# A change to a kernel

A Trainium2 kernel in Tile for eight cores. Each change is traced through the code before it is run; then its result is given, and at the end why.

## The reference

~~~python
import numpy as np
import jax
import jax.numpy as jnp
def _softmax(x, axis=-1):
    return jax.nn.softmax(x, axis=axis)
def _gelu(x):
    return jax.nn.gelu(x, approximate=True)
def _silu(x):
    return jax.nn.silu(x)
def _sigmoid(x):
    return jax.nn.sigmoid(x)
def _layernorm(x, axis=-1, eps=1e-05):
    m = jnp.mean(x, axis=axis, keepdims=True)
    v = jnp.var(x, axis=axis, keepdims=True)
    return (x - m) / jnp.sqrt(v + eps)
def _scatter_add(tgt, idx, src, axis=0):
    return tgt.at[idx].add(src)
def _segment_sum(src, seg, n):
    return jax.ops.segment_sum(src, seg, n)
kernel_name = 'mk_prb_d1_jaxref_r8_b68d18'
def setup_float32(seed: int=0):
    np.random.seed(seed)
    _w = jnp.asarray
    def _L0_attn_setup():
        import jax, jax.numpy as jnp
        import numpy as np
        INV_SQRT_M = 1.0 / np.sqrt(256.0).astype(np.float32)
        def _kernel_features(x, random_matrix):
            x_proj = jnp.einsum('bhsd,dm->bhsm', x, random_matrix)
            return (jax.nn.elu(x_proj) + 1.0) * INV_SQRT_M
        key = jax.random.key(0)
        ks = jax.random.split(key, 7)
        B, S, D, H, M = (4, 512, 128, 16, 32)
        hd = D // H
        std = 1.0 / np.sqrt(D)
        return {'x': jax.random.normal(ks[0], (B, S, D), jnp.float32), 'Wq': jax.random.normal(ks[1], (D, D), jnp.float32) * std, 'bq': jnp.zeros((D,), jnp.float32), 'Wk': jax.random.normal(ks[2], (D, D), jnp.float32) * std, 'bk': jnp.zeros((D,), jnp.float32), 'Wv': jax.random.normal(ks[3], (D, D), jnp.float32) * std, 'bv': jnp.zeros((D,), jnp.float32), 'Wo': jax.random.normal(ks[4], (D, D), jnp.float32) * std, 'bo': jnp.zeros((D,), jnp.float32), 'random_matrix': jax.random.normal(ks[5], (hd, M), jnp.float32)}
    _L0_attn_in = _L0_attn_setup()
    def _L0_ffn_setup():
        import jax, jax.numpy as jnp
        import numpy as np
        D = 128
        H = 512
        O = 128
        E = 8
        K = 2
        key = jax.random.key(0)
        ks = jax.random.split(key, 8)
        B, S = (2, 256)
        x = jax.random.normal(ks[0], (B, S, D), dtype=jnp.float32)
        s = 0.02
        Wr = jax.random.normal(ks[1], (D, E), dtype=jnp.float32) * s
        br = jnp.zeros((E,), dtype=jnp.float32)
        W1 = jax.random.normal(ks[2], (E, D, H), dtype=jnp.float32) * s
        b1 = jnp.zeros((E, H), dtype=jnp.float32)
        W2 = jax.random.normal(ks[3], (E, H, O), dtype=jnp.float32) * s
        b2 = jnp.zeros((E, O), dtype=jnp.float32)
        return {'x': x, 'Wr': Wr, 'br': br, 'W1': W1, 'b1': b1, 'W2': W2, 'b2': b2}
    _L0_ffn_in = _L0_ffn_setup()
    _d = {'L0_attn_x': _L0_attn_in['x'], 'L0_attn_Wq': _L0_attn_in['Wq'], 'L0_attn_bq': _L0_attn_in['bq'], 'L0_attn_Wk': _L0_attn_in['Wk'], 'L0_attn_bk': _L0_attn_in['bk'], 'L0_attn_Wv': _L0_attn_in['Wv'], 'L0_attn_bv': _L0_attn_in['bv'], 'L0_attn_Wo': _L0_attn_in['Wo'], 'L0_attn_bo': _L0_attn_in['bo'], 'L0_attn_random_matrix': _L0_attn_in['random_matrix'], 'L0_ffn_Wr': _L0_ffn_in['Wr'], 'L0_ffn_br': _L0_ffn_in['br'], 'L0_ffn_W1': _L0_ffn_in['W1'], 'L0_ffn_b1': _L0_ffn_in['b1'], 'L0_ffn_W2': _L0_ffn_in['W2'], 'L0_ffn_b2': _L0_ffn_in['b2']}
    _x0 = _d['L0_attn_x']
    _d['L0_attn_x'] = jax.random.normal(jax.random.fold_in(jax.random.key(0), 1), (16, 256, 128), dtype=_x0.dtype)
    del _x0
    return _d
def reference_float32(L0_attn_x, L0_attn_Wq, L0_attn_bq, L0_attn_Wk, L0_attn_bk, L0_attn_Wv, L0_attn_bv, L0_attn_Wo, L0_attn_bo, L0_attn_random_matrix, L0_ffn_Wr, L0_ffn_br, L0_ffn_W1, L0_ffn_b1, L0_ffn_W2, L0_ffn_b2):
    def _L0_attn_ref(x, Wq, bq, Wk, bk, Wv, bv, Wo, bo, random_matrix):
        import jax, jax.numpy as jnp
        import numpy as np
        INV_SQRT_M = 1.0 / np.sqrt(256.0).astype(np.float32)
        def _kernel_features(x, random_matrix):
            x_proj = jnp.einsum('bhsd,dm->bhsm', x, random_matrix)
            return (jax.nn.elu(x_proj) + 1.0) * INV_SQRT_M
        B, S, D = x.shape
        hd, M = random_matrix.shape
        H = D // hd
        q = (x @ Wq + bq).reshape(B, S, H, hd).transpose(0, 2, 1, 3)
        k = (x @ Wk + bk).reshape(B, S, H, hd).transpose(0, 2, 1, 3)
        v = (x @ Wv + bv).reshape(B, S, H, hd).transpose(0, 2, 1, 3)
        q_prime = _kernel_features(q, random_matrix)
        k_prime = _kernel_features(k, random_matrix)
        kv = jnp.einsum('bhsm,bhsd->bhmd', k_prime, v)
        k_sum = k_prime.sum(axis=2)
        out = jnp.einsum('bhsm,bhmd->bhsd', q_prime, kv)
        normalizer = jnp.einsum('bhsm,bhm->bhs', q_prime, k_sum)[..., None]
        normalizer = jnp.maximum(normalizer, 1e-06)
        out = out / normalizer
        out = out.transpose(0, 2, 1, 3).reshape(B, S, D)
        return out @ Wo + bo
    def _L0_ffn_ref(x, Wr, br, W1, b1, W2, b2):
        import jax, jax.numpy as jnp
        import numpy as np
        D = 128
        H = 512
        O = 128
        E = 8
        K = 2
        B, S, _ = x.shape
        T = B * S
        xf = x.reshape(T, D)
        logits = xf @ Wr + br
        topk_logits, topk_idx = jax.lax.top_k(logits, K)
        gates = jax.nn.softmax(topk_logits, axis=1)
        dense_gates = jnp.zeros((T, E), dtype=logits.dtype).at[jnp.arange(T)[:, None], topk_idx].set(gates)
        h = jax.nn.relu(jnp.einsum('td,edh->teh', xf, W1) + b1)
        y = jnp.einsum('teh,eho->teo', h, W2) + b2
        out = jnp.einsum('te,teo->to', dense_gates, y)
        return out.reshape(B, S, O)
    x = L0_attn_x
    xn = _layernorm(x, axis=-1)
    x = x + _L0_attn_ref(xn, L0_attn_Wq, L0_attn_bq, L0_attn_Wk, L0_attn_bk, L0_attn_Wv, L0_attn_bv, L0_attn_Wo, L0_attn_bo, L0_attn_random_matrix) + _L0_ffn_ref(xn, L0_ffn_Wr, L0_ffn_br, L0_ffn_W1, L0_ffn_b1, L0_ffn_W2, L0_ffn_b2)
    return x
_drawn_inputs = setup_float32
def setup_float32(seed=0):
    import zlib
    import numpy as np
    out = dict(_drawn_inputs(seed))
    spreads = {'L0_attn_bq': (0.0, 2.0),
     'L0_attn_bk': (0.0, 2.0),
     'L0_attn_bv': (0.0, 0.1),
     'L0_attn_bo': (0.0, 0.1),
     'L0_ffn_br': (0.0, 0.1),
     'L0_ffn_b1': (0.0, 0.382),
     'L0_ffn_b2': (0.0, 0.1)}
    factors = {'L0_attn_Wq': 3.366}
    for name, (base, spread) in spreads.items():
        noise = np.random.default_rng([zlib.crc32(name.encode()), seed]).standard_normal(out[name].shape)
        drawn = base * np.exp(spread * noise) if base else spread * noise
        out[name] = jnp.asarray(drawn.astype(out[name].dtype))
    for name, factor in factors.items():
        out[name] = (out[name] * factor).astype(out[name].dtype)
    return out
def setup_inputs():
    return {k: jnp.asarray(v).astype(jnp.bfloat16) for k, v in setup_float32(0).items()}
def reference(**inputs):
    out = reference_float32(**{k: v.astype(jnp.float32) for k, v in inputs.items()})
    return jax.tree.map(lambda v: v.astype(jnp.bfloat16), out)
~~~

## The kernel

This version passes the check below.

~~~python
import concourse.bass as bass
import concourse.tile as tile
from concourse import mybir
from concourse.libnrt import (
    PhysicalAddress,
    get_dma_mask_from_physical,
    logical_to_physical_core_id,
)
from concourse.kernels.custom_comms.operand import DstId, remote_transfer
ACT = mybir.ActivationFunctionType
OP = mybir.AluOpType
BF = mybir.dt.bfloat16
F32 = mybir.dt.float32
U16 = mybir.dt.uint16
POOL = mybir.EngineType.Pool
ENG = mybir.EngineType
E = 8
def input_shard_spec():
    return {"L0_attn_x": (("core_a", "core_b", "hbm"), None, None)}
def kernel(tc, ins, outs):
    nc = tc.nc
    x = ins["L0_attn_x"]
    out = outs[0]
    W1, W2 = ins["L0_ffn_W1"], ins["L0_ffn_W2"]
    b1, b2 = ins["L0_ffn_b1"], ins["L0_ffn_b2"]
    with (
        tc.sbuf_pool(name="const", bufs=1) as cp,
        tc.sbuf_pool(name="work", bufs=1) as wp,
        tc.sbuf_pool(name="hbuf", bufs=4) as hp,
        tc.psum_pool(name="big", bufs=3) as pb,
        tc.psum_pool(name="acc", bufs=1) as pa,
        tc.manual_schedule(engines={ENG.PE, ENG.Activation, ENG.DVE, ENG.Pool, ENG.SP}),
    ):
        def psum():
            return pb.tile([128, 2, 512], F32, name="big")
        def apsum():
            return pa.tile([128, 2, 512], F32, name="acc")
        R = ins["L0_attn_random_matrix"]
        x_sb = wp.tile([128, 2, 2, 128], BF, name="x_sb")
        wq = cp.tile([128, 128], BF, name="wq")
        wk = cp.tile([128, 128], BF, name="wk")
        rrep = cp.tile([128, 32], BF, name="rrep")
        wrv = cp.tile([128, 136], BF, name="wrv")
        wrvb = cp.tile([128, 136], BF, name="wrvb")
        w1 = cp.tile([128, E, 512], BF, name="w1")
        w1b = cp.tile([128, E, 512], BF, name="w1b")
        w2 = cp.tile([128, E, 4, 128], BF, name="w2")
        wo = cp.tile([128, 128], BF, name="wo")
        b2x = cp.tile([128, 128], BF, name="b2x")
        def load_w1(e0, n):
            es = slice(e0, e0 + n)
            nc.sync.dma_start(out=w1[0:127, es, :], in_=W1[es, 0:127, :].rearrange("e d h -> d e h"))
            nc.sync.dma_start(out=w1b[:, es, :], in_=W1[es, 127, :].partition_broadcast(128))
        def load_w2(e0, n):
            es = slice(e0, e0 + n)
            nc.sync.dma_start(out=w2[:, es], in_=W2[es].rearrange("e (p c) o -> p e c o", c=4))
        nc.sync.dma_start(out=x_sb[:], in_=x.rearrange("b (p i) d -> p b i d", i=2))
        nc.scalar.dma_start(out=rrep[:], in_=R[:, :].partition_broadcast(16))
        nc.scalar.dma_start(out=wk[:], in_=ins["L0_attn_Wk"][:, :])
        nc.scalar.preload_act_table_set("natural_log_exp_and_others")
        nc.sync.dma_start(out=wq[:], in_=ins["L0_attn_Wq"][:, :])
        nc.sync.dma_start(out=wrv[0:127, 0:8], in_=ins["L0_ffn_Wr"][0:127, :])
        nc.sync.dma_start(out=wrvb[:, 0:8], in_=ins["L0_ffn_Wr"][127, :].partition_broadcast(128))
        nc.sync.dma_start(out=wrv[0:127, 8:136], in_=ins["L0_attn_Wv"][0:127, :])
        nc.sync.dma_start(out=wrvb[:, 8:136], in_=ins["L0_attn_Wv"][127, :].partition_broadcast(128))
        load_w1(0, 2)
        load_w1(2, 2)
        load_w2(0, 4)
        load_w1(4, 4)
        load_w2(4, 4)
        ident = cp.tile([128, 128], BF, name="ident")
        nc.gpsimd.memset(ident[:], 1.0)
        nc.gpsimd.affine_select(out=ident[:], in_=ident[:], compare_op=OP.is_equal, fill=0.0, base=0, pattern=[[-1, 128]], channel_multiplier=1)
        wt = [cp.tile([128, 128], BF, name=f"wt{n}") for n in range(2)]
        nc.gpsimd.dma_start(out=wt[0][:, 127:128], in_=ins["L0_attn_bk"].rearrange("(p o) -> p o", o=1))
        smat = cp.tile([128, 128], BF, name="smat")
        nc.gpsimd.affine_select(out=smat[:], in_=ident[:], compare_op=OP.is_ge, fill=-1.0, base=126, pattern=[[0, 128]], channel_multiplier=-1)
        e127 = cp.tile([128, 1], F32, name="e127")
        epst = cp.tile([128, 1], F32, name="epst")
        neg1 = cp.tile([128, 1], F32, name="neg1")
        nc.gpsimd.memset(epst[:], 1e-5)
        nc.gpsimd.tensor_copy(e127[:], ident[:, 127:128])
        nc.gpsimd.memset(neg1[:], -1.0)
        bd = cp.tile([128, 16, 32], BF, name="bd")
        nc.gpsimd.affine_select(out=bd[:], in_=rrep[:].unsqueeze(1).broadcast_to([128, 16, 32]), compare_op=OP.is_ge, fill=0.0, base=0, pattern=[[-8, 16], [0, 32]], channel_multiplier=1)
        nc.gpsimd.affine_select(out=bd[:], in_=bd[:], compare_op=OP.is_ge, fill=0.0, base=7, pattern=[[8, 16], [0, 32]], channel_multiplier=-1)
        nc.gpsimd.dma_start(out=wt[1][:, 127:128], in_=ins["L0_attn_bq"].rearrange("(p o) -> p o", o=1))
        nc.gpsimd.dma_start(out=wrv[127:128, 0:8], in_=ins["L0_ffn_br"][None, :])
        nc.gpsimd.dma_start(out=wrv[127:128, 8:136], in_=ins["L0_attn_bv"][None, :])
        nc.gpsimd.dma_start(out=w1[127:128, :, :], in_=b1[:, :][None])
        iota8 = cp.tile([128, 8], U16, name="iota8")
        nc.gpsimd.iota(iota8[:], pattern=[[1, 8]], base=0, channel_multiplier=0, allow_small_or_imprecise_dtypes=True)
        hm4 = cp.tile([128, 4], BF, name="hm4")
        nc.gpsimd.memset(hm4[:], 1.0)
        nc.gpsimd.affine_select(out=hm4[:], in_=hm4[:], compare_op=OP.is_ge, fill=0.0, base=0, pattern=[[-32, 4]], channel_multiplier=1)
        nc.gpsimd.affine_select(out=hm4[:], in_=hm4[:], compare_op=OP.is_ge, fill=0.0, base=31, pattern=[[32, 4]], channel_multiplier=-1)
        nc.vector.memset(b2x[:], 0.0)
        gext = wp.tile([128, 4, 128], BF, name="gext")
        nc.vector.memset(gext[:], 0.0)
        nc.vector.memset(gext[:, :, 8:9], 1.0)
        xn = wp.tile([128, 4, 128], BF, name="xn")
        nc.vector.memset(xn[:, :, 127:128], 1.0)
        vext = wp.tile([128, 4, 16, 9], BF, name="vext")
        nc.vector.memset(vext[:, :, :, 8:9], 1.0)
        every = [wp.tile([128, 8, 256], BF, name=f"every{b}") for b in range(2)]
        xf = x_sb[:].rearrange("p b i d -> p (b i) d")
        st = wp.tile([128, 4, 6], F32, name="st")
        mv = wp.tile([128, 4, 2], F32, name="mv")
        rs = wp.tile([128, 4], F32, name="rs")
        xT = wp.tile([128, 512], BF, name="xT")
        def fold_t(n, w):
            pt = psum()
            nc.tensor.matmul(pt[:, 0, 0:128], lhsT=w[:], rhs=smat[:], start=True, stop=True)
            nc.scalar.copy(wt[n][:, 0:127], pt[:, 0, 0:127])
        def fold_m(n):
            pf = psum()
            nc.tensor.matmul(pf[:, 0, :], lhsT=wt[n][:], rhs=bd[:].rearrange("p h m -> p (h m)"), start=True, stop=True)
            f = cp.tile([128, 512], BF, name=f"wf{n}")
            nc.scalar.activation(f[:], pf[:, 0, :], ACT.Identity, bias=e127[:])
            return f
        def stats(b):
            for t in (2 * b, 2 * b + 1):
                nc.vector.bn_stats(out=st[:, t, :], in_=xf[:, t, :])
            for t in (2 * b, 2 * b + 1):
                nc.vector.bn_aggr(out=mv[:, t, :], in_=st[:, t, :])
            sl = slice(2 * b, 2 * b + 2)
            nc.scalar.activation(rs[:, sl], mv[:, sl, 1], ACT.Ln, bias=epst[:])
            nc.scalar.activation(rs[:, sl], rs[:, sl], ACT.Exp, scale=-0.5)
        def normalize(b):
            for t in (2 * b, 2 * b + 1):
                nc.vector.tensor_scalar(out=xn[:, t, 0:127], in0=xf[:, t, 0:127], scalar1=mv[:, t, 0:1], scalar2=rs[:, t : t + 1], op0=OP.subtract, op1=OP.mult)
            pt = apsum()
            ptb = pt[:].bitcast(BF)
            for i in range(2):
                nc.tensor.transpose(out=ptb[:, 0, i * 128 : i * 128 + 128], in_=xn[:, 2 * b + i, :], identity=ident[:])
            nc.vector.tensor_copy(xT[:, b * 256 : b * 256 + 256], ptb[:, 0, 0:256])
        stats(0)
        stats(1)
        fold_t(0, wk)
        normalize(0)
        fold_t(1, wq)
        wkf = fold_m(0)
        normalize(1)
        nc.vector.tensor_sub(wrv[0:127, :], wrv[0:127, :], wrvb[0:127, :])
        pl = apsum()
        for t in range(4):
            nc.tensor.matmul(pl[:, 0, t * 8 : t * 8 + 8], lhsT=xT[:, t * 128 : t * 128 + 128], rhs=wrv[:, 0:8], start=True, stop=True)
        lg = pl[:, 0, 0:32].rearrange("p (t e) -> p t e", e=8)
        mx = wp.tile([128, 4, 8], F32, name="mx")
        mi = wp.tile([128, 4, 8], U16, name="mi")
        for t in range(4):
            nc.vector.max(out=mx[:, t, :], in_=lg[:, t, :])
        g12 = wp.tile([128, 4, 2], F32, name="g12")
        dd = wp.tile([128, 4], F32, name="dd")
        nc.vector.tensor_sub(dd[:], mx[:, :, 1], mx[:, :, 0])
        nc.scalar.activation(dd[:], dd[:], ACT.Exp)
        wqf = fold_m(1)
        for t in range(4):
            nc.vector.max_index(out=mi[:, t, :], in_max=mx[:, t, :], in_values=lg[:, t, :])
        dp = wp.tile([128, 4], F32, name="dp")
        nc.vector.tensor_scalar(out=dp[:], in0=dd[:], scalar1=1.0, scalar2=None, op0=OP.add)
        nc.vector.reciprocal(g12[:, :, 0], dp[:])
        nc.vector.tensor_mul(g12[:, :, 1], g12[:, :, 0], dd[:])
        gm = wp.tile([128, 4, 2, 8], F32, name="gm")
        nc.vector.tensor_tensor(out=gm[:], in0=iota8[:].unsqueeze(1).unsqueeze(1).broadcast_to([128, 4, 2, 8]), in1=mi[:, :, 0:2].unsqueeze(3).broadcast_to([128, 4, 2, 8]), op=OP.is_equal)
        nc.vector.tensor_tensor(out=gm[:], in0=gm[:], in1=g12[:].unsqueeze(3).broadcast_to([128, 4, 2, 8]), op=OP.mult)
        nc.vector.tensor_add(gext[:, :, 0:8], gm[:, :, 0, :], gm[:, :, 1, :])
        kp = wp.tile([128, 4, 512], BF, name="kp")
        qp = wp.tile([128, 4, 512], BF, name="qp")
        def phi(dst, src):
            e = hp.tile([128, 2, 512], BF, name="e")
            nc.scalar.activation(e[:], src, ACT.Exp, bias=neg1[:])
            nc.vector.scalar_tensor_tensor(out=dst, in0=e[:], scalar=1.0, in1=src, op0=OP.min, op1=OP.max)
        def kproj(b):
            pk = psum()
            for i in range(2):
                t = 2 * b + i
                nc.tensor.matmul(pk[:, i, :], lhsT=xT[:, t * 128 : t * 128 + 128], rhs=wkf[:], start=True, stop=True)
            phi(kp[:, 2 * b : 2 * b + 2, :], pk[:])
        def qproj(gg):
            pq = psum()
            for j in range(2):
                g = 2 * gg + j
                nc.tensor.matmul(pq[:, j, :], lhsT=wqf[:, g * 128 : g * 128 + 128], rhs=xT[:], start=True, stop=True)
            phi(qp[:, 2 * gg : 2 * gg + 2, :], pq[:])
        kproj(0)
        kproj(1)
        pv = psum()
        for t in range(4):
            nc.tensor.matmul(pv[:, 0, t * 128 : t * 128 + 128], lhsT=xT[:, t * 128 : t * 128 + 128], rhs=wrv[:, 8:136], start=True, stop=True)
        nc.scalar.copy(vext[:, :, :, 0:8], pv[:, 0, :].rearrange("p (t h d) -> p t h d", t=4, d=8))
        pt = apsum()
        ptb = pt[:].bitcast(BF)
        for t in range(4):
            nc.tensor.transpose(out=ptb[:, 0, t * 128 : t * 128 + 128], in_=gext[:, t, :], identity=ident[:])
        gT = wp.tile([128, 512], BF, name="gT")
        nc.vector.tensor_copy(gT[:], ptb[:, 0, 0:512])
        G1 = wp.tile([128, E, 256], BF, name="G1")
        gdram = nc.dram_tensor("gdram", [8, 256], BF)
        nc.sync.dma_start(out=gdram[:, :], in_=gT[0:8, 256:512])
        nc.sync.dma_start(out=G1[:], in_=gdram[:, :].partition_broadcast(128))
        nc.sync.dma_start(out=wo[:], in_=ins["L0_attn_Wo"][:, :])
        nc.sync.dma_start(out=b2x[0:8, :], in_=b2[:, :])
        nc.sync.dma_start(out=b2x[8:9, :], in_=ins["L0_attn_bo"][None, :])
        xg = wp.tile([128, 2, E, 256], BF, name="xg")
        ND = 8
        diag = wp.tile([128, 2, ND, 128], BF, name="diag")
        def make_diag(e):
            nc.gpsimd.affine_select(
                out=diag[:, :, e, :],
                in_=gext[:, 0:2, e : e + 1].broadcast_to([128, 2, 128]),
                compare_op=OP.is_equal, fill=0.0, base=0, pattern=[[0, 2], [-1, 128]], channel_multiplier=1,
            )
        def xg_diag(e0, n, on_act, pool=psum):
            pg = pool()
            pgv = pg[:].rearrange("p a (c t) -> p (a c) t", c=2)
            for j in range(n):
                for i in range(2):
                    nc.tensor.matmul(pgv[:, j, i * 128 : i * 128 + 128], lhsT=xn[:, i, :], rhs=diag[:, i, e0 + j, :], start=True, stop=True)
            if on_act:
                nc.scalar.copy(xg[:, 0, e0 : e0 + n, :], pgv[:, 0:n, :])
            else:
                nc.vector.tensor_copy(xg[:, 0, e0 : e0 + n, :], pgv[:, 0:n, :])
        def w1sub(eng, e):
            eng.tensor_sub(w1[0:127, e, :], w1[0:127, e, :], w1b[0:127, e, :])
        w1sub(nc.vector, 0)
        w1sub(nc.vector, 1)
        for e in range(4):
            make_diag(e)
        w1sub(nc.gpsimd, 2)
        w1sub(nc.gpsimd, 3)
        for e in range(4, 8):
            make_diag(e)
        for e in range(4, 8):
            w1sub(nc.gpsimd, e)
        for b in range(2):
            nc.gpsimd.memset(every[b][:], 0.0)
        accs = {}
        w1v = w1[:].rearrange("p e (h c) -> p e h c", c=4)
        def up(b, e, on_act):
            ph = psum()
            phv = ph[:].rearrange("p a (c t) -> p (a c) t", c=2)
            src = xg[:, b, e, :] if on_act or b == 0 else xT[:, 256:512]
            for c in range(4):
                nc.tensor.matmul(phv[:, c, :], lhsT=w1v[:, e, :, c], rhs=src, start=True, stop=True)
            h = hp.tile([128, 4, 256], BF, name="h")
            if on_act:
                nc.scalar.activation(h[:], phv[:], ACT.Relu)
            elif b == 0:
                nc.vector.tensor_scalar(out=h[:], in0=phv[:], scalar1=0.0, scalar2=None, op0=OP.max)
            else:
                nc.vector.scalar_tensor_tensor(out=h[:], in0=phv[:], scalar=0.0, in1=G1[:, e, :].unsqueeze(1).broadcast_to([128, 4, 256]), op0=OP.max, op1=OP.mult)
            return h
        def down(b, e, h, i, first=False, last=False):
            for c in range(4):
                nc.tensor.matmul(accs[b][:, i, 0:128], lhsT=h[:, c, i * 128 : i * 128 + 128], rhs=w2[:, e, c, :], start=(first and c == 0), stop=(last and c == 3))
        def new_acc(b):
            accs[b] = pa.tile([128, 2, 512], F32, name="acc")
        def bias(b):
            for i in range(2):
                t = 2 * b + i
                nc.tensor.matmul(accs[b][:, i, 0:128], lhsT=gT[:, t * 128 : t * 128 + 128], rhs=b2x[:], start=False, stop=False)
        def gate_x(b, e0, n):
            nc.vector.tensor_tensor(
                out=xg[:, b, e0 : e0 + n, :],
                in0=G1[:, e0 : e0 + n, :],
                in1=xT[:, b * 256 : b * 256 + 256].unsqueeze(1).broadcast_to([128, n, 256]),
                op=OP.mult,
            )
        vf = vext[:].rearrange("p t h d -> p t (h d)")
        kvm = wp.tile([128, 8, 4, 9], BF, name="kvm")
        kvf = kvm[:].rearrange("p n h d -> p n (h d)")
        def kv():
            pkv = psum()
            for b in range(2):
                for g in range(4):
                    o = (b * 4 + g) * 36
                    for i in range(2):
                        t = 2 * b + i
                        nc.tensor.matmul(pkv[:, 0, o : o + 36], lhsT=kp[:, t, g * 128 : g * 128 + 128], rhs=vf[:, t, g * 36 : g * 36 + 36], start=(i == 0), stop=(i == 1))
            nc.vector.tensor_tensor(
                out=kvm[:],
                in0=pkv[:, 0, 0:288].rearrange("p (n h d) -> p n h d", n=8, d=9),
                in1=hm4[:].unsqueeze(1).unsqueeze(3).broadcast_to([128, 8, 4, 9]),
                op=OP.mult,
            )
        aT = wp.tile([128, 512], BF, name="aT")
        ans = {}
        def attn_num(b):
            pat = psum()
            for i in range(2):
                t = 2 * b + i
                for g in range(4):
                    nc.tensor.matmul(pat[:, i, g * 36 : g * 36 + 36], lhsT=qp[:, g, t * 128 : t * 128 + 128], rhs=kvf[:, b * 4 + g, :], start=True, stop=True)
            pav = pat[:, :, 0:144].rearrange("p i (h d) -> p i h d", d=9)
            nm = wp.tile([128, 2, 16], F32, name=f"nm{b}")
            nc.vector.tensor_scalar(out=nm[:], in0=pav[:, :, :, 8], scalar1=256e-6, scalar2=None, op0=OP.max)
            nc.vector.reciprocal(nm[:], nm[:])
            an = wp.tile([128, 2, 16, 8], BF, name=f"an{b}")
            nc.vector.tensor_tensor(out=an[:], in0=pav[:, :, :, 0:8], in1=nm[:].unsqueeze(3).broadcast_to([128, 2, 16, 8]), op=OP.mult)
            ans[b] = an
        def attn_T(b):
            an = ans[b]
            pt = psum()
            ptb = pt[:].bitcast(BF)
            for i in range(2):
                nc.tensor.transpose(out=ptb[:, 0, i * 128 : i * 128 + 128], in_=an[:, i].rearrange("p h d -> p (h d)"), identity=ident[:])
            nc.scalar.copy(aT[:, b * 256 : b * 256 + 256], ptb[:, 0, 0:256])
        def attn_out(b):
            for i in range(2):
                t = 2 * b + i
                nc.tensor.matmul(accs[b][:, i, 0:128], lhsT=aT[:, t * 128 : t * 128 + 128], rhs=wo[:], start=False, stop=False)
        groups = [list(range(8))]
        outv = out.rearrange("(r b) (p i) d -> b p r (i d)", b=2, i=2)
        def finish_half(cc, b):
            ob = wp.tile([128, 2, 128], BF, name=f"ob{b}")
            nc.vector.tensor_tensor(out=ob[:], in0=accs[b][:, :, 0:128], in1=x_sb[:, b], op=OP.add)
            obf = ob[:].rearrange("p i d -> p (i d)")
            for arm in tc.SwitchCoreId([POOL], n=256):
                base = arm.logical - arm.logical % 8
                phys = [logical_to_physical_core_id(base + r, arm.node_id_4, trn_type="TRN2") for r in range(8)]
                masks = [get_dma_mask_from_physical(p, phys[0]) for p in phys]
                r = arm.logical % 8
                if r == 0:
                    total = sum(bin(m).count("1") for m in masks[1:])
                    cc.wait_entry_barrier(synchronizes=[every[b][:]])
                    cc.wait_inc(cc.sems[b], total, acquire=[every[b][:]])
                else:
                    dst = PhysicalAddress.from_phys(phys[0])
                    cc.remote_dma_fused([
                        remote_transfer(
                            dst_ids=[DstId(rid=dst.rid, pnc=dst.pnc)],
                            dma_engine_mask=masks[r],
                            remote_sem=cc.sems[b].sem,
                            src=obf,
                            dst=every[b][:, r, :],
                        )
                    ])
            nc.sync.dma_start(out=outv[b, :, 0, :], in_=obf)
            nc.sync.dma_start(out=outv[b, :, 1:8, :], in_=every[b][:, 1:8, :])
        with tc.collective(replica_groups=groups, shared_outs=[every[0][:], every[1][:]], sems=2) as cc:
            hs = {}
            def dn(b, e, **kw):
                for i in range(2):
                    down(b, e, hs[b, e], i, **kw)
            def u(b, e, on_act):
                hs[b, e] = up(b, e, on_act)
            xg_diag(0, 2, True, apsum)
            u(0, 0, True)
            qproj(0)
            xg_diag(2, 2, False, apsum)
            u(0, 1, True)
            new_acc(0)
            dn(0, 0, first=True)
            qproj(1)
            u(0, 2, True)
            dn(0, 1)
            xg_diag(4, 4, True)
            u(0, 3, True)
            kv()
            dn(0, 2)
            u(0, 4, False)
            bias(0)
            dn(0, 3)
            attn_num(0)
            u(0, 5, True)
            dn(0, 4)
            u(0, 6, False)
            attn_num(1)
            dn(0, 5)
            attn_T(0)
            u(0, 7, True)
            gate_x(1, 0, 1)
            gate_x(1, 2, 2)
            dn(0, 6)
            attn_T(1)
            u(1, 1, False)
            attn_out(0)
            u(1, 0, True)
            dn(0, 7, last=True)
            finish_half(cc, 0)
            u(1, 2, True)
            new_acc(1)
            dn(1, 1, first=True)
            u(1, 4, False)
            dn(1, 0)
            bias(1)
            attn_out(1)
            gate_x(1, 5, 3)
            u(1, 3, True)
            dn(1, 2)
            u(1, 6, False)
            dn(1, 4)
            u(1, 5, True)
            dn(1, 3)
            u(1, 7, True)
            dn(1, 6)
            for i in range(2):
                down(1, 5, hs[1, 5], i)
                down(1, 7, hs[1, 7], i, last=True)
            finish_half(cc, 1)
~~~

## The check

Each version is built for the chip and then run in the instruction-level simulator with its race detector on. The run must end, and the outputs must be finite and agree with the reference within bounds. A version can fail by a data race, a semaphore race, a deadlock, NaN or inf, wrong values, a read of memory that it has not written, or a refusal by the build. The simulator fills memory that was never written with NaN and refuses most reads of bytes that still belong to an earlier tile. Tile gives a tile its slot at its first write; tiles of one tag take their slots in the order in which the code first writes them, while other ready work may be reordered; a deadlock over slots is found when the kernel is built.

## Change 1, to the kernel above

~~~diff
--- before.py
+++ after.py
@@ -47,6 +47,9 @@
         w2 = cp.tile([128, E, 4, 128], BF, name="w2")
         wo = cp.tile([128, 128], BF, name="wo")
         b2x = cp.tile([128, 128], BF, name="b2x")
+        zero = cp.tile([128, 512], BF, name="zero")
+        nc.vector.memset(zero[:], 0.0)
+        nc.vector.memset(b2x[:], 0.0)
         def load_w1(e0, n):
             es = slice(e0, e0 + n)
             nc.sync.dma_start(out=w1[0:127, es, :], in_=W1[es, 0:127, :].rearrange("e d h -> d e h"))
@@ -63,9 +66,13 @@
         nc.sync.dma_start(out=wrvb[:, 0:8], in_=ins["L0_ffn_Wr"][127, :].partition_broadcast(128))
         nc.sync.dma_start(out=wrv[0:127, 8:136], in_=ins["L0_attn_Wv"][0:127, :])
         nc.sync.dma_start(out=wrvb[:, 8:136], in_=ins["L0_attn_Wv"][127, :].partition_broadcast(128))
+        nc.sync.dma_start(out=w1[127:128, :, :], in_=b1[:, :][None])
         load_w1(0, 2)
         load_w1(2, 2)
         load_w2(0, 4)
+        nc.sync.dma_start(out=wo[:], in_=ins["L0_attn_Wo"][:, :])
+        nc.sync.dma_start(out=b2x[0:8, :], in_=b2[:, :])
+        nc.sync.dma_start(out=b2x[8:9, :], in_=ins["L0_attn_bo"][None, :])
         load_w1(4, 4)
         load_w2(4, 4)
         ident = cp.tile([128, 128], BF, name="ident")
@@ -81,20 +88,18 @@
         nc.gpsimd.memset(epst[:], 1e-5)
         nc.gpsimd.tensor_copy(e127[:], ident[:, 127:128])
         nc.gpsimd.memset(neg1[:], -1.0)
+        nc.gpsimd.dma_start(out=wt[1][:, 127:128], in_=ins["L0_attn_bq"].rearrange("(p o) -> p o", o=1))
+        nc.gpsimd.dma_start(out=wrv[127:128, 0:8], in_=ins["L0_ffn_br"][None, :])
+        nc.gpsimd.dma_start(out=wrv[127:128, 8:136], in_=ins["L0_attn_bv"][None, :])
         bd = cp.tile([128, 16, 32], BF, name="bd")
         nc.gpsimd.affine_select(out=bd[:], in_=rrep[:].unsqueeze(1).broadcast_to([128, 16, 32]), compare_op=OP.is_ge, fill=0.0, base=0, pattern=[[-8, 16], [0, 32]], channel_multiplier=1)
         nc.gpsimd.affine_select(out=bd[:], in_=bd[:], compare_op=OP.is_ge, fill=0.0, base=7, pattern=[[8, 16], [0, 32]], channel_multiplier=-1)
-        nc.gpsimd.dma_start(out=wt[1][:, 127:128], in_=ins["L0_attn_bq"].rearrange("(p o) -> p o", o=1))
-        nc.gpsimd.dma_start(out=wrv[127:128, 0:8], in_=ins["L0_ffn_br"][None, :])
-        nc.gpsimd.dma_start(out=wrv[127:128, 8:136], in_=ins["L0_attn_bv"][None, :])
-        nc.gpsimd.dma_start(out=w1[127:128, :, :], in_=b1[:, :][None])
         iota8 = cp.tile([128, 8], U16, name="iota8")
         nc.gpsimd.iota(iota8[:], pattern=[[1, 8]], base=0, channel_multiplier=0, allow_small_or_imprecise_dtypes=True)
         hm4 = cp.tile([128, 4], BF, name="hm4")
         nc.gpsimd.memset(hm4[:], 1.0)
         nc.gpsimd.affine_select(out=hm4[:], in_=hm4[:], compare_op=OP.is_ge, fill=0.0, base=0, pattern=[[-32, 4]], channel_multiplier=1)
         nc.gpsimd.affine_select(out=hm4[:], in_=hm4[:], compare_op=OP.is_ge, fill=0.0, base=31, pattern=[[32, 4]], channel_multiplier=-1)
-        nc.vector.memset(b2x[:], 0.0)
         gext = wp.tile([128, 4, 128], BF, name="gext")
         nc.vector.memset(gext[:], 0.0)
         nc.vector.memset(gext[:, :, 8:9], 1.0)
@@ -103,6 +108,11 @@
         vext = wp.tile([128, 4, 16, 9], BF, name="vext")
         nc.vector.memset(vext[:, :, :, 8:9], 1.0)
         every = [wp.tile([128, 8, 256], BF, name=f"every{b}") for b in range(2)]
+        def warm(n):
+            pw = apsum()
+            for j in range(n):
+                nc.tensor.matmul(pw[:, j % 2, :], lhsT=zero[:, 0:128], rhs=zero[:], start=True, stop=True)
+        warm(7)
         xf = x_sb[:].rearrange("p b i d -> p (b i) d")
         st = wp.tile([128, 4, 6], F32, name="st")
         mv = wp.tile([128, 4, 2], F32, name="mv")
@@ -185,23 +195,6 @@
             phi(qp[:, 2 * gg : 2 * gg + 2, :], pq[:])
         kproj(0)
         kproj(1)
-        pv = psum()
-        for t in range(4):
-            nc.tensor.matmul(pv[:, 0, t * 128 : t * 128 + 128], lhsT=xT[:, t * 128 : t * 128 + 128], rhs=wrv[:, 8:136], start=True, stop=True)
-        nc.scalar.copy(vext[:, :, :, 0:8], pv[:, 0, :].rearrange("p (t h d) -> p t h d", t=4, d=8))
-        pt = apsum()
-        ptb = pt[:].bitcast(BF)
-        for t in range(4):
-            nc.tensor.transpose(out=ptb[:, 0, t * 128 : t * 128 + 128], in_=gext[:, t, :], identity=ident[:])
-        gT = wp.tile([128, 512], BF, name="gT")
-        nc.vector.tensor_copy(gT[:], ptb[:, 0, 0:512])
-        G1 = wp.tile([128, E, 256], BF, name="G1")
-        gdram = nc.dram_tensor("gdram", [8, 256], BF)
-        nc.sync.dma_start(out=gdram[:, :], in_=gT[0:8, 256:512])
-        nc.sync.dma_start(out=G1[:], in_=gdram[:, :].partition_broadcast(128))
-        nc.sync.dma_start(out=wo[:], in_=ins["L0_attn_Wo"][:, :])
-        nc.sync.dma_start(out=b2x[0:8, :], in_=b2[:, :])
-        nc.sync.dma_start(out=b2x[8:9, :], in_=ins["L0_attn_bo"][None, :])
         xg = wp.tile([128, 2, E, 256], BF, name="xg")
         ND = 8
         diag = wp.tile([128, 2, ND, 128], BF, name="diag")
@@ -347,6 +340,20 @@
                 hs[b, e] = up(b, e, on_act)
             xg_diag(0, 2, True, apsum)
             u(0, 0, True)
+            pv = psum()
+            for t in range(4):
+                nc.tensor.matmul(pv[:, 0, t * 128 : t * 128 + 128], lhsT=xT[:, t * 128 : t * 128 + 128], rhs=wrv[:, 8:136], start=True, stop=True)
+            nc.scalar.copy(vext[:, :, :, 0:8], pv[:, 0, :].rearrange("p (t h d) -> p t h d", t=4, d=8))
+            pt = apsum()
+            ptb = pt[:].bitcast(BF)
+            for t in range(4):
+                nc.tensor.transpose(out=ptb[:, 0, t * 128 : t * 128 + 128], in_=gext[:, t, :], identity=ident[:])
+            gT = wp.tile([128, 512], BF, name="gT")
+            nc.vector.tensor_copy(gT[:], ptb[:, 0, 0:512])
+            G1 = wp.tile([128, E, 256], BF, name="G1")
+            gdram = nc.dram_tensor("gdram", [8, 256], BF)
+            nc.sync.dma_start(out=gdram[:, :], in_=gT[0:8, 256:512])
+            nc.sync.dma_start(out=G1[:], in_=gdram[:, :].partition_broadcast(128))
             qproj(0)
             xg_diag(2, 2, False, apsum)
             u(0, 1, True)
~~~

### Trace

1. The diff by hunk.
   - Hunk 1 adds `zero`, a [128, 512] BF tile in `const` with a vector memset, and moves the `b2x` memset up.
   - Hunk 2 moves the bias row `w1[127:128]` from the Pool queue to the SP queue. It also moves the loads of `wo`, `b2x[0:8]` and `b2x[8:9]` earlier on SP.
   - Hunk 3 moves three Pool DMAs (the `wt[1]` column and two `wrv` row pieces) ahead of the `bd` selects, and drops the old `b2x` memset.
   - Hunk 4 adds `warm(7)`: seven matmuls into an `acc` tile.
   - Hunks 5 and 6 move the block with `pv`, `vext`, `pt`, `gT`, `G1` and `gdram` from before `xg` to after `u(0, 0, True)`, inside the collective.

2. Space. `zero` costs 512 × 2 = 1024 bytes per partition. The larger tiles (`w1`, `w1b`, `w2`, `xg` at 8 KiB each, `hp` at 4 × 2 KiB for each of two tags) leave the total far below the roughly 208 KiB usable. PSUM does not grow: `big` is 3 × 2 banks and `acc` is 1 × 2, together 8.

3. `b2x`: can the memset now land on top of the loaded rows? The order in the code is `nc.vector.memset(b2x[:], 0.0)`, then the SP DMAs into rows 0:8 and 8:9. The overlapping write gives Tile a dependency, so SP waits for the DVE memset. That memset is the second DVE instruction and depends on nothing, so SP cannot be held for ever, nor can `load_w1(4, 4)` behind it. Rows 9 to 127 stay zero, and `gext` columns 9 to 127 are zero too, so `bias` sums finite zeros there. Removing the later memset is necessary for the values and it was removed.

4. `w1[127:128]` on SP. Source and destination are both bf16, so no cast is asked of the hardware queue, and [1, 8, 512] matches `b1[:, :][None]`. `load_w1` writes rows 0:127, and `w1sub` touches only `w1[0:127, e, :]`, so nothing overwrites row 127. `up` reads `w1v[:, e, :, c]` over all 128 rows; Tile makes that matmul wait both for this DMA and for the subtraction. A DMA wait is needed and is per-transfer, so its position in a queue does not carry the argument.

5. The Pool DMAs. `wt[1][:, 127:128]` was only allocated before; the other columns are written by `nc.scalar.copy(wt[n][:, 0:127], ...)`, disjoint bytes. `fold_m(1)` reads all of `wt[1]` afterwards. The `wrv` row 127 pieces are disjoint from rows 0:127, and `tensor_sub(wrv[0:127, :], ...)` leaves that row alone. The moved DMAs wait on no later Pool instruction, so Pool proceeds to `bd`, which needs only `rrep`.

6. `warm(7)`. Are the operands legal and written? lhsT is [128, 128] bf16 and rhs [128, 512] bf16, giving 512 fp32 columns, exactly one bank; j = 0, 2, 4, 6 go to bank 0 of the tile and j = 1, 3, 5 to bank 1, all with `start=True`. `zero` is memset by DVE earlier, so PE waits for that write. `apsum` is defined above the call.

7. Does a tile that nobody reads block the single `acc` slot? Its release depends on all accessors, here seven matmuls on PE. The next `acc` tile is `pt` of `normalize(0)`, whose first writer is also PE. The Trainium skill states that matmuls complete in program order and PSUM writes land in issue order. The transposes cover columns 0 to 255 in bf16, and only `ptb[:, 0, 0:256]` is read, so the leftover zeros never get into a value. Later groups start with `start=True`, which clears the bits for their bank.

8. `acc` order after the change: `pw`, two `pt`, `pl`, `xg_diag(0)`, moved `pt`, `xg_diag(2)`, `accs[0]`, `accs[1]`. Does this form a cycle with the in-order engines?
   - `xg_diag(0)` on PE waits for the DVE `max_index` readers of `pl`. Those stand earlier on DVE than anything depending on `xg`.
   - Moved `pt` waits for the ACT copy of `xg_diag(0)`. On ACT that copy precedes the Relu of `u(0, 0)` and the `vext` copy, so it does not wait on PE's transposes.
   - `xg_diag(2)` waits for the DVE copy into `gT`. On DVE this follows `w1sub` 0 and 1 and the kproj `phi` work, and precedes `phi` of `qproj(0)`. It needs only the transposes, which PE issues before `qproj(0)`.
   - `new_acc(0)` waits for the DVE copy of `xg_diag(2)`, unchanged.
   No edge runs backwards.

9. `big` with three slots. The sequence is now `kproj(0)`, `kproj(1)`, `u(0, 0)`, `pv`, `qproj(0)`, `u(0, 1)`. With `wqf`'s `pf` just before `kproj(0)`, `u(0, 0)` reuses the slot freed by the ACT Identity. `pv` needs `kproj(0)` released by its `phi` on DVE, which was issued earlier. `qproj(0)` needs `kproj(1)` likewise, and `u(0, 1)` needs the Relu of `u(0, 0)` on ACT. Each release stands ahead of the request.

10. Moved producers against first readers.
   - `vext`: columns 8 memset by DVE early, 0:8 written by ACT here; `kv()` comes after `u(0, 3)`.
   - `gT`: first read by `bias(0)` after `u(0, 4)`.
   - `G1`: written through `gdram` on SP; first read by `gate_x(1, 0, 1)` after `u(0, 7)`, then by `u(1, 1, False)`.
   - Nothing in `xg_diag`, `make_diag`, `qproj` or `up(0, ...)` reads them; `make_diag` uses `gext`, not `gT`.
   `up`, `bias` and `gate_x` are closures over `kernel`, and `with` opens no Python scope, so the names bind before those calls run.

11. The DRAM bounce. The second DMA reads `gdram` after the first writes it; the skill warns that the same queue does not order them, so a completion wait is required. Both access the same `gdram` handle, and Tile's access history tracks that RAW pair. Moving the pair inside the collective changes neither the handle nor its order. SP work after it is the output stores only, which occur much later, so nothing that feeds `gT` sits behind the pair.

12. The collective. `every` still gets its Pool memsets before entry, and `finish_half`, `cc.sems`, masks and waits are untouched. The moved block touches no shared output or remote semaphore.

13. Weighing. No fault was met. The riskiest access is the moved `pt` in the one-slot `acc` tag between two `xg_diag` tiles; `nc.vector.tensor_copy(gT[:], ptb[:, 0, 0:512])`, which waits only on earlier work, closes it. The remaining doubt lies with the `gdram` bounce inside the collective. The forecast is a pass.

Verdict before the run: it passes the check (chance of passing: 88 in 100).

### Result

The version passed the check.

## Why change 1 passed

A near version gave wrong values:

~~~text
AssertionError: relative error 1.154101e-01 > 2e-2
assert 0.11541006581673241 < 0.02
~~~

From that version to this one:

~~~diff
--- before.py
+++ after.py
@@ -48,4 +48,7 @@
         wo = cp.tile([128, 128], BF, name="wo")
         b2x = cp.tile([128, 128], BF, name="b2x")
+        zero = cp.tile([128, 512], BF, name="zero")
+        nc.vector.memset(zero[:], 0.0)
+        nc.vector.memset(b2x[:], 0.0)
         def load_w1(e0, n):
             es = slice(e0, e0 + n)
@@ -98,7 +101,4 @@
         nc.gpsimd.affine_select(out=hm4[:], in_=hm4[:], compare_op=OP.is_ge, fill=0.0, base=0, pattern=[[-32, 4]], channel_multiplier=1)
         nc.gpsimd.affine_select(out=hm4[:], in_=hm4[:], compare_op=OP.is_ge, fill=0.0, base=31, pattern=[[32, 4]], channel_multiplier=-1)
-        zero = cp.tile([128, 512], BF, name="zero")
-        nc.vector.memset(zero[:], 0.0)
-        nc.vector.memset(b2x[:], 0.0)
         gext = wp.tile([128, 4, 128], BF, name="gext")
         nc.vector.memset(gext[:], 0.0)
~~~

The place that could most easily have broken is `b2x`, because its loads moved up. Change 1 issues `nc.sync.dma_start(out=b2x[0:8, :], in_=b2[:, :])` and the `bo` row after `load_w2(0, 4)` and the `wo` load. What keeps them right is `nc.vector.memset(b2x[:], 0.0)` standing above `load_w1`, so in code order the zeros come first and the rows land on them.

In the near version the same memset stood after the `hm4` selects, which is below those loads: the diff has no other hunk, so the loads sit where change 1 puts them. Tile orders two writes of the same bytes in the order in which the code writes them, so the memset then came last, legally and without a race, and rows 0 to 8 became zero. `bias(b)` then added nothing: the gated `b2` and `bo` vanished from the output. That gives finite values and the message `relative error 1.154101e-01 > 2e-2`; both biases are drawn with spread 0.1. The `zero` tile moved too, but it holds zeros in either place and is written before `warm`.

The moved `pv`, `gT` and `G1` block holds because its first readers outside the block, `kv()`, `bias(0)` and `gate_x(1, 0, 1)`, all come later.

On a chip. No chip run of this version is shown, and a pass in the simulator leaves that open.

The trace in hindsight. The forecast was right. Step 3 decided it: it named the memset landing on the loaded rows, quoted the order that prevents it, and noted that the old memset had to go. Steps 7 and 8 close the one-slot `acc` tag, and step 11 the DRAM bounce.

Step 9 holds on recount: `xg_diag(0, 2, True, apsum)` takes no `big` slot, and the three slots hold `pf`, `kproj(0)`, `kproj(1)` when `u(0, 0)` asks for one.

Step 10 is false where it says that `gT` is first read by `bias(0)`: the DMA into `gdram` reads it first, inside the moved block and after the copy that writes it, so the conclusion stands. The result settles the doubt left in step 13 about the `gdram` bounce inside the collective.

To carry over. When a load is moved earlier in a Tile kernel, check that any memset of the same bytes still stands above it in the code, since Tile keeps the written order of two writes of the same bytes and a later memset silently erases the loaded rows.
